# A change to a kernel

A Trainium2 kernel in raw Bass. Each change is traced through the code before it is run; then its result is given, and at the end why.

## The inputs

The reference program's inputs, by name, type and shape:

~~~text
x: float32 [32, 32, 256]
cond_2048: float32 [32, 256]
L0_cond_W_ih: float32 [256, 768]
L0_cond_W_hh: float32 [256, 768]
L0_cond_b_ih: float32 [768]
L0_cond_b_hh: float32 [768]
L1_cond_W_emb: float32 [256, 512]
L1_cond_b_emb: float32 [512]
L1_cond_g_norm: float32 [256]
L1_cond_W_qkv: float32 [256, 768]
L1_cond_g_q: float32 [16]
L1_cond_g_k: float32 [16]
L1_cond_W_out: float32 [256, 256]
~~~

## The kernel

This version passes the check below.

~~~python
from contextlib import ExitStack
import concourse.bass as bass
from concourse import mybir
F32 = mybir.dt.float32
BF16 = mybir.dt.bfloat16
ALU = mybir.AluOpType
ACT = mybir.ActivationFunctionType
AX = mybir.AxisListType
P = 128
B, T, D = 32, 32, 256
J = 4
C = D // J
A = D // P
G = 4
HEADS, DH = 16, 16
NT = B * T // P
BT = P // T
HC = P // DH
NB = 4
LAG_T, LAG_S, LAG_M, LAG_E, LAG_P, LAG_PV, LAG_O, LAG_Y = (NB + k for k in (0, 1, 2, 3, 3, 4, 4, 5))
turns = range(NT + LAG_Y + 1 + 1)
VW = BT * DH + BT
EPS = 1e-6
EMB_STEP = 3
WARM = 12
def due(i, lag):
    return 0 <= i - lag < NT
def batch(k):
    return slice(NB * k, NB * k + NB)
def build(nc, x, cond, w_ih, w_hh, b_ih, b_hh, w_emb, b_emb, g_norm, w_qkv, g_q, g_k, w_out, out, x1_dram):
    with ExitStack() as ctx:
        def sb(name, shape, dt=F32):
            return ctx.enter_context(nc.sbuf_tensor(name, shape, dt))
        def sem(name):
            return ctx.enter_context(nc.semaphore(name))
        X = sb("X", [P, T, C])
        Wih = sb("Wih", [P, A, 3 * D])
        Whh = sb("Whh", [P, A, 3 * D])
        Wemb = sb("Wemb", [P, A, 2 * D])
        Wqkv = sb("Wqkv", [P, A, 3 * D])
        Wout = sb("Wout", [P, A, D])
        bih = sb("bih", [1, 3 * D])
        bhh = sb("bhh", [1, 3 * D])
        bemb_jb = sb("bemb_jb", [P, 2, C])
        gnorm_jb = sb("gnorm_jb", [P, C])
        gq_p = sb("gq_p", [P, 1])
        gk_p = sb("gk_p", [P, 1])
        ident = sb("ident", [P, P])
        same_b = sb("same_b", [P, P])
        head_mask = sb("head_mask", [P, HC])
        ones3 = sb("ones3", [P, 32], BF16)
        bias3 = sb("bias3", [P, 4, D], BF16)
        bsum = sb("bsum", [1, 4, D])
        bhi = sb("bhi", [1, 4, D], BF16)
        blo = sb("blo", [1, 4, D])
        bmid = sb("bmid", [1, 4, D], BF16)
        warm = sb("warm", [P, 512])
        H = sb("H", [P, T + 1, C])
        hT = sb("hT", [P, 2, A, 32])
        condT = sb("condT", [P, A, 32])
        xT = sb("xT", [P, 2, A, 32])
        r_sb = sb("r_sb", [P, C])
        z_sb = sb("z_sb", [P, C])
        n_sb = sb("n_sb", [P, C])
        rh = sb("rh", [P, C])
        zh = sb("zh", [P, C])
        u_sb = sb("u_sb", [P, C])
        X1 = sb("X1", [P, T, C])
        sq_junk = sb("sq_junk", [P, 2, C])
        ssq = sb("ssq", [P, T])
        ms = sb("ms", [P, T])
        half = sb("half", [P, T])
        rms = sb("rms", [P, T])
        gain = sb("gain", [P, C])
        shift = sb("shift", [P, C])
        y0 = sb("y0", [P, C])
        y = sb("y", [P, C])
        yT = sb("yT", [P, A, B, T])
        x1tok = sb("x1tok", [P, NT, D])
        sq = sb("sq", [P, 2 * D])
        qk = sb("qk", [P, NT, 2 * D])
        qkss = sb("qkss", [P, NT, 2 * HEADS])
        qkms = sb("qkms", [P, NT, 2 * HEADS])
        qkinv = sb("qkinv", [P, NT, 2 * HEADS])
        qkr = sb("qkr", [P, NT, 2 * HEADS])
        qkn = sb("qkn", [P, 2, 2 * D])
        qT = sb("qT", [P, 2, A, P])
        kT = sb("kT", [P, A, P])
        kblk = sb("kblk", [P, 2, A, HC, P])
        vblk = sb("vblk", [P, 3, HEADS, VW])
        mx = sb("mx", [P, 2, HEADS])
        sm = sb("sm", [P, 3, HEADS, T])
        ex = sb("ex", [P, HEADS * T])
        pT = sb("pT", [P, 2, HEADS * T])
        rden = sb("rden", [P, 4, BT])
        on = sb("on", [P, BT, 2, 2, DH])
        oT = sb("oT", [P, 2, A, BT, T])
        fin = sb("fin", [P, 2, D])
        banks = [ctx.enter_context(nc.psum_tensor(f"bank{i}", [P, 512], F32)) for i in range(8)]
        psA = [banks[0][:, 0:3 * C], banks[1][:, 0:3 * C]]
        psZ = [banks[2][:, 0:C], banks[3][:, 0:C]]
        npre = banks[4][:, 0:C]
        psE = banks[7][:, 0:2 * C]
        psM = banks[6][:, 0:T]
        psQK = [banks[4], banks[5]]
        psV = banks[6]
        psT = banks[7]
        psS = [banks[0], banks[1]]
        psO = banks[2]
        psY = banks[3]
        d_cond, d_whh, d_wih, d_bias = sem("d_cond"), sem("d_whh"), sem("d_wih"), sem("d_bias")
        d_x = [sem(f"d_x{i}") for i in range(3)]
        d_emb, d_qkv, d_out_w, d_gqk = sem("d_emb"), sem("d_qkv"), sem("d_out_w"), sem("d_gqk")
        d_x1st, d_x1ld = sem("d_x1st"), sem("d_x1ld")
        d_res = [sem("d_res0"), sem("d_res1")]
        c_warm, c_condT = sem("c_warm"), sem("c_condT")
        c_same, c_ident, c_mask, c_ones3, c_bias = (sem(s) for s in ("c_same", "c_ident", "c_mask", "c_ones3", "c_bias"))
        c_gk, c_wout, c_v = sem("c_gk"), sem("c_wout"), sem("c_v")
        p_rh, p_Z = sem("p_rh"), sem("p_Z")
        a_r, a_z, a_n = sem("a_r"), sem("a_z"), sem("a_n")
        v_rh, v_npre, v_zh, v_u, v_h, v_hT, v_xT = (sem(s) for s in (
            "v_rh", "v_npre", "v_zh", "v_u", "v_h", "v_hT", "v_xT"))
        v_x1, a_ss, p_ss, v_ms, g_half, g_rms, v_y0, v_y, v_yT = (sem(s) for s in (
            "v_x1", "a_ss", "p_ss", "v_ms", "g_half", "g_rms", "v_y0", "v_y", "v_yT"))
        p_E, v_gs = sem("p_E"), sem("v_gs")
        p_qk, p_v, p_t, p_s, p_o, p_y = (sem(s) for s in ("p_qk", "p_v", "p_t", "p_s", "p_o", "p_y"))
        a_sq, a_qk, a_rr, a_q, a_k, a_kb, a_v, a_e = (sem(s) for s in (
            "a_sq", "a_qk", "a_rr", "a_q", "a_k", "a_kb", "a_v", "a_e"))
        g_qkn, v_ms2, v_inv, v_ss, v_kb, v_mx, v_sm, v_pT, v_rd, v_on, v_oT, v_fin = (sem(s) for s in (
            "g_qkn", "v_ms2", "v_inv", "v_ss", "v_kb", "v_mx", "v_sm", "v_pT", "v_rd", "v_on", "v_oT", "v_fin"))
        x_jb = x.rearrange("b t (j c) -> j b t c", j=J)
        x1_jb = x1_dram.rearrange("b t (j c) -> j b t c", j=J)
        cond_jb = cond.rearrange("b (j c) -> j b c", j=J)
        x1_tok = x1_dram.rearrange("(n b) t d -> (b t) n d", n=NT)
        out_tok = out.rearrange("(n b) t d -> n (b t) d", n=NT)
        def rows_T(w):
            return w.rearrange("(j a i) n -> a j i n", a=A, i=32)
        XCUT = [0, 4, 12, T]
        block = ctx.enter_context(nc.Block())
        @block.sync
        def _(sp):
            for j in range(J):
                sp.dma_start(H[32 * j:32 * j + 32, 0, :], cond_jb[j]).then_inc(d_cond, 16)
            for a in range(A):
                sp.dma_start(Whh[:, a, :], rows_T(w_hh)[a]).then_inc(d_whh, 16)
            for a in range(A):
                sp.dma_start(Wemb[:, a, :], rows_T(w_emb)[a]).then_inc(d_emb, 16)
            for j in range(J):
                jb = slice(32 * j, 32 * j + 32)
                sp.dma_start(gnorm_jb[jb, :], g_norm.rearrange("(j o c) -> j o c", j=J, o=1)[j].broadcast_to([32, C])).then_inc(d_emb, 16)
                sp.dma_start(bemb_jb[jb, :, :],
                             b_emb.rearrange("(s j o c) -> j o s c", j=J, s=2, o=1)[j].broadcast_to([32, 2, C])).then_inc(d_emb, 16)
            for a in range(A):
                sp.dma_start(Wqkv[:, a, :], rows_T(w_qkv)[a]).then_inc(d_qkv, 16)
                sp.dma_start(Wout[:, a, :], w_out[P * a:P * a + P, :]).then_inc(d_out_w, 16)
            for h in range(HC):
                sp.dma_start(gq_p[DH * h:DH * h + DH, :], g_q.rearrange("(d o) -> d o", o=1)).then_inc(d_gqk, 16)
                sp.dma_start(gk_p[DH * h:DH * h + DH, :], g_k.rearrange("(d o) -> d o", o=1)).then_inc(d_gqk, 16)
            for q in range(T // 8):
                sp.wait_ge(v_x1, 8 * q + 8)
                for j in range(J):
                    sp.dma_start(x1_jb[j][:, 8 * q:8 * q + 8, :], X1[32 * j:32 * j + 32, 8 * q:8 * q + 8, :]).then_inc(d_x1st, 16)
            sp.wait_ge(d_x1st, 16 * J * (T // 8))
            sp.dma_start(x1tok[:, :, :], x1_tok).then_inc(d_x1ld, 16)
            for n in range(NT):
                sp.wait_ge(v_fin, n + 1)
                sp.dma_start(out_tok[n], fin[:, n % 2, :]).then_inc(d_res[n % 2], 16)
            for k in range(2):
                sp.wait_ge(d_res[k], 16 * (NT // 2))
        @block.gpsimd
        def _(pool):
            pool.memset(ones3[:, :], 0.0).then_inc(c_ones3, 1)
            pool.wait_ge(c_ones3, 1)
            for r in range(3):
                pool.memset(ones3[32 * r:32 * r + 1, :], 1.0).then_inc(c_ones3, 1)
                pool.wait_ge(c_ones3, 2 + r)
            pool.memset(half[:, :], -0.5).then_inc(g_half, 1)
            pool.wait_ge(g_half, 1)
            pool.memset(same_b[:, :], 0.0).then_inc(c_same, 1)
            for k in range(J):
                pool.wait_ge(c_same, 1 + k)
                v = same_b[:, :].rearrange("p (j b) -> p j b", j=J)
                pool.affine_select(out=v, in_=v, compare_op=ALU.not_equal, fill=1.0, base=-32 * k,
                                   pattern=[[0, J], [-1, 32]], channel_multiplier=1).then_inc(c_same, 1)
            pool.wait_ge(c_same, 1 + J)
            pool.memset(ident[:, :], 0.0).then_inc(c_ident, 1)
            pool.wait_ge(c_ident, 1)
            pool.affine_select(out=ident[:, :], in_=ident[:, :], compare_op=ALU.not_equal, fill=1.0, base=0,
                               pattern=[[-1, P]], channel_multiplier=1).then_inc(c_ident, 1)
            pool.wait_ge(c_ident, 2)
            pool.memset(head_mask[:, :], 1.0).then_inc(c_mask, 1)
            pool.wait_ge(c_mask, 1)
            pool.affine_select(out=head_mask[:, :], in_=head_mask[:, :], compare_op=ALU.is_ge, fill=0.0, base=0,
                               pattern=[[-DH, HC]], channel_multiplier=1).then_inc(c_mask, 1)
            pool.wait_ge(c_mask, 2)
            pool.affine_select(out=head_mask[:, :], in_=head_mask[:, :], compare_op=ALU.is_ge, fill=0.0, base=DH - 1,
                               pattern=[[DH, HC]], channel_multiplier=-1).then_inc(c_mask, 1)
            pool.wait_ge(c_mask, 3)
            for k in range(3):
                pool.memset(vblk[:, k, :, :], 0.0).then_inc(c_v, 1)
                pool.wait_ge(c_v, k + 1)
            for b in range(BT):
                for k in range(3):
                    pool.memset(vblk[32 * b:32 * b + 32, k, :, BT * DH + b:BT * DH + b + 1], 1.0).then_inc(c_v, 1)
            pool.wait_ge(c_v, 3 + 3 * BT)
            for q in range(T // G):
                pool.wait_ge(v_ms, q + 1)
                pool.tensor_tensor(rms[:, G * q:G * q + G], ms[:, G * q:G * q + G], half[:, G * q:G * q + G],
                                   ALU.pow).then_inc(g_rms, 1)
            for n in range(NT):
                pool.wait_ge(a_rr, n // NB + 1)
                pool.wait_ge(a_qk, n + 1)
                if n >= 2:
                    pool.wait_ge(p_t, n - 1)
                pool.tensor_tensor(qkn[:, n % 2, :].rearrange("p (h d) -> p h d", d=DH),
                                   qk[:, n, :].rearrange("p (h d) -> p h d", d=DH),
                                   qkr[:, n, :].unsqueeze(2).broadcast_to([P, 2 * HEADS, DH]), ALU.mult).then_inc(g_qkn, 1)
        @block.scalar
        def _(act):
            act.dma_start(bih[:, :], b_ih.rearrange("(o n) -> o n", o=1)).then_inc(d_bias, 16)
            act.dma_start(bhh[:, :], b_hh.rearrange("(o n) -> o n", o=1)).then_inc(d_bias, 16)
            for part in range(3):
                for j in range(J):
                    s = slice(XCUT[part], XCUT[part + 1])
                    act.dma_start(X[32 * j:32 * j + 32, s, :], x_jb[j][:, s, :]).then_inc(d_x[part], 16)
                if part == 0:
                    for a in range(A):
                        act.dma_start(Wih[:, a, :], rows_T(w_ih)[a]).then_inc(d_wih, 16)
            def sum_squares(t):
                act.wait_ge(v_x1, t + 1)
                if t >= 2:
                    act.wait_ge(a_ss, t - 1)
                act.activation(sq_junk[:, t % 2, :], X1[:, t, :], ACT.Square, accum_out=ssq[:, t:t + 1]).then_inc(a_ss, 1)
            for t in range(T):
                act.wait_ge(p_rh, t + 1)
                if t >= 1:
                    act.wait_ge(v_rh, t)
                act.activation(r_sb[:, :], psA[t % 2][:, 0:C], ACT.Sigmoid).then_inc(a_r, 1)
                act.wait_ge(p_Z, t + 1)
                if t >= 1:
                    act.wait_ge(v_u, t)
                act.activation(z_sb[:, :], psZ[t % 2], ACT.Sigmoid).then_inc(a_z, 1)
                act.wait_ge(v_npre, t + 1)
                if t >= 1:
                    act.wait_ge(v_u, t)
                act.activation(n_sb[:, :], npre, ACT.Tanh).then_inc(a_n, 1)
                if t >= 1:
                    sum_squares(t - 1)
            sum_squares(T - 1)
            def squares(n):
                act.wait_ge(p_qk, n + 1)
                if n >= 1:
                    act.wait_ge(v_ss, n)
                act.activation(sq[:, :], psQK[n % 2][:, :], ACT.Square).then_inc(a_sq, 1)
                act.activation(qk[:, n, :], psQK[n % 2][:, :], ACT.Copy).then_inc(a_qk, 1)
            def roots(k):
                act.wait_ge(v_inv, k + 1)
                act.activation(qkr[:, batch(k), :], qkinv[:, batch(k), :], ACT.Sqrt).then_inc(a_rr, 1)
            def v_operand(n):
                act.wait_ge(p_v, n + 1)
                act.wait_ge(c_v, 3 + 3 * BT)
                if n >= 3:
                    act.wait_ge(p_o, n - 2)
                for b in range(BT):
                    rows = slice(32 * b, 32 * b + 32)
                    act.activation(vblk[rows, n % 3, :, DH * b:DH * b + DH],
                                   psV[rows, 0:D].rearrange("p (h d) -> p h d", d=DH), ACT.Copy).then_inc(a_v, 1)
            def k_T(n):
                act.wait_ge(p_t, n + 1)
                if n >= 1:
                    act.wait_ge(v_kb, n)
                    act.wait_ge(a_kb, (HC // 2) * n)
                act.activation(kT[:, :, :], psT[:, 2 * P:4 * P].rearrange("p (a t) -> p a t", a=A), ACT.Copy).then_inc(a_k, 1)
            def q_T(n):
                act.wait_ge(c_gk, 2)
                if n >= 2:
                    act.wait_ge(p_s, n - 1)
                act.activation(qT[:, n % 2, :, :], psT[:, 0:2 * P].rearrange("p (a t) -> p a t", a=A), ACT.Copy,
                               scale=gq_p[:, 0:1]).then_inc(a_q, 1)
                act.wait_ge(a_k, n + 1)
                for h in range(HC // 2):
                    act.activation(kblk[:, n % 2, :, h, :], kT[:, :, :], ACT.Copy,
                                   scale=head_mask[:, h:h + 1]).then_inc(a_kb, 1)
            def exps(n):
                act.wait_ge(v_sm, n + 1)
                if n >= 1:
                    act.wait_ge(v_pT, n)
                act.activation(ex[:, :], sm[:, n % 3, :, :].rearrange("p h k -> p (h k)"), ACT.Exp).then_inc(a_e, 1)
            for i in turns:
                if due(i, LAG_T):
                    k_T(i - LAG_T)
                if i < NT:
                    squares(i)
                if i % NB == NB - 1 and i < NT:
                    roots(i // NB)
                if due(i, LAG_E):
                    exps(i - LAG_E)
                if due(i, LAG_T):
                    q_T(i - LAG_T)
                if due(i, LAG_S):
                    v_operand(i - LAG_S)
        @block.vector
        def _(dve):
            dve.memset(warm[:, :], 0.0).then_inc(c_warm, 1)
            dve.wait_ge(d_bias, 32)
            dve.tensor_tensor(bsum[:, 0, :], bih[:, 0:D], bhh[:, 0:D], ALU.add).then_inc(c_bias, 1)
            dve.tensor_tensor(bsum[:, 3, :], bih[:, D:2 * D], bhh[:, D:2 * D], ALU.add).then_inc(c_bias, 1)
            dve.tensor_copy(bsum[:, 1, :], bhh[:, 2 * D:3 * D]).then_inc(c_bias, 1)
            dve.tensor_copy(bsum[:, 2, :], bih[:, 2 * D:3 * D]).then_inc(c_bias, 1)
            dve.wait_ge(c_bias, 4)
            dve.tensor_copy(bhi[:, :, :], bsum[:, :, :]).then_inc(c_bias, 1)
            dve.wait_ge(c_bias, 5)
            dve.tensor_tensor(blo[:, :, :], bsum[:, :, :], bhi[:, :, :], ALU.subtract).then_inc(c_bias, 1)
            dve.wait_ge(c_bias, 6)
            dve.tensor_copy(bmid[:, :, :], blo[:, :, :]).then_inc(c_bias, 1)
            dve.memset(bias3[:, :, :], 0.0).then_inc(c_bias, 1)
            dve.wait_ge(c_bias, 8)
            dve.tensor_copy(bias3[0:1, :, :], bhi[:, :, :]).then_inc(c_bias, 1)
            dve.tensor_copy(bias3[32:33, :, :], bmid[:, :, :]).then_inc(c_bias, 1)
            dve.tensor_tensor(bias3[64:65, :, :], blo[:, :, :], bmid[:, :, :], ALU.subtract).then_inc(c_bias, 1)
            def part_of(t):
                return 0 if t < XCUT[1] else 1 if t < XCUT[2] else 2
            def x_transpose(t):
                dve.wait_ge(d_x[part_of(t)], 16 * J)
                if t >= 2:
                    dve.wait_ge(p_Z, t - 1)
                dve.transpose(xT[:, t % 2, :, :].rearrange("p a b -> p (a b)"), X[:, t, :]).then_inc(v_xT, 1)
            dve.wait_ge(d_cond, 16 * J)
            dve.transpose(hT[:, 0, :, :].rearrange("p a b -> p (a b)"), H[:, 0, :]).then_inc(v_hT, 1)
            dve.transpose(condT[:, :, :].rearrange("p a b -> p (a b)"), H[:, 0, :]).then_inc(c_condT, 1)
            x_transpose(0)
            x_transpose(1)
            def residual(t):
                dve.wait_ge(v_h, t + 1)
                dve.tensor_tensor(X1[:, t, :], X[:, t, :], H[:, t + 1, :], ALU.add).then_inc(v_x1, 1)
            def mean_square(q):
                dve.wait_ge(p_ss, q + 1)
                dve.tensor_scalar(ms[:, G * q:G * q + G], psM[:, G * q:G * q + G], 1.0 / D, EPS,
                                  ALU.mult, ALU.add).then_inc(v_ms, 1)
            def norm(t):
                dve.wait_ge(g_rms, t // G + 1)
                dve.wait_ge(v_x1, t + 1)
                dve.wait_ge(v_gs, 3)
                dve.scalar_tensor_tensor(out=y0[:, :], in0=X1[:, t, :], scalar=rms[:, t:t + 1], in1=gain[:, :],
                                         op0=ALU.mult, op1=ALU.mult).then_inc(v_y0, 1)
                dve.wait_ge(v_y0, t + 1)
                dve.tensor_tensor(y[:, :], y0[:, :], shift[:, :], ALU.add).then_inc(v_y, 1)
                dve.wait_ge(v_y, t + 1)
                dve.transpose(yT[:, :, :, t], y[:, :]).then_inc(v_yT, 1)
            def conditioning():
                dve.wait_ge(d_emb, 16 * (A + 2 * J))
                dve.wait_ge(p_E, 1)
                dve.scalar_tensor_tensor(out=gain[:, :], in0=psE[:, 0:C], scalar=1.0, in1=bemb_jb[:, 0, :],
                                         op0=ALU.add, op1=ALU.add).then_inc(v_gs, 1)
                dve.tensor_tensor(shift[:, :], psE[:, C:2 * C], bemb_jb[:, 1, :], ALU.add).then_inc(v_gs, 1)
                dve.wait_ge(v_gs, 1)
                dve.tensor_tensor(gain[:, :], gain[:, :], gnorm_jb[:, :], ALU.mult).then_inc(v_gs, 1)
            LAG = G + 2
            for t in range(T):
                h_new = H[:, t + 1, :]
                dve.wait_ge(a_r, t + 1)
                dve.tensor_tensor(rh[:, :], psA[t % 2][:, C:2 * C], r_sb[:, :], ALU.mult).then_inc(v_rh, 1)
                dve.wait_ge(v_rh, t + 1)
                dve.tensor_tensor(npre, psA[t % 2][:, 2 * C:3 * C], rh[:, :], ALU.add).then_inc(v_npre, 1)
                dve.wait_ge(a_z, t + 1)
                dve.tensor_tensor(zh[:, :], z_sb[:, :], H[:, t, :], ALU.mult).then_inc(v_zh, 1)
                dve.wait_ge(a_n, t + 1)
                dve.scalar_tensor_tensor(out=u_sb[:, :], in0=z_sb[:, :], scalar=1.0, in1=n_sb[:, :],
                                         op0=ALU.subtract, op1=ALU.mult).then_inc(v_u, 1)
                dve.wait_ge(v_u, t + 1)
                dve.tensor_tensor(h_new, zh[:, :], u_sb[:, :], ALU.subtract).then_inc(v_h, 1)
                dve.wait_ge(v_h, t + 1)
                if t < T - 1:
                    dve.transpose(hT[:, (t + 1) % 2, :, :].rearrange("p a b -> p (a b)"), h_new).then_inc(v_hT, 1)
                residual(t)
                if t + 2 < T:
                    x_transpose(t + 2)
                if t == EMB_STEP:
                    conditioning()
                if t % G == 1 and t > G:
                    mean_square(t // G - 1)
                if t >= LAG + 1:
                    norm(t - LAG - 1)
            mean_square(T // G - 1)
            for t in range(T - LAG - 1, T):
                norm(t)
            dve.wait_ge(d_gqk, 16 * 2 * HC)
            dve.wait_ge(c_mask, 3)
            dve.wait_ge(c_ident, 2)
            dve.tensor_scalar(gq_p[:, :], gq_p[:, :], DH ** -0.5, None, ALU.mult).then_inc(c_gk, 1)
            dve.tensor_scalar(head_mask[:, :], head_mask[:, :], gk_p[:, 0:1], None, ALU.mult).then_inc(c_gk, 1)
            dve.wait_ge(d_out_w, 16 * A)
            for a in range(A):
                dve.tensor_tensor(Wout[:, a, P * a:P * a + P], Wout[:, a, P * a:P * a + P], ident[:, :],
                                  ALU.add).then_inc(c_wout, 1)
            def qk_sums(n):
                dve.wait_ge(a_sq, n + 1)
                dve.tensor_reduce(qkss[:, n, :], sq[:, :].rearrange("p (h d) -> p h d", d=DH), AX.X, ALU.add).then_inc(v_ss, 1)
            def inverses(k):
                dve.wait_ge(v_ss, NB * k + NB)
                dve.tensor_scalar(qkms[:, batch(k), :], qkss[:, batch(k), :], 1.0 / DH, EPS, ALU.mult, ALU.add).then_inc(v_ms2, 1)
                dve.wait_ge(v_ms2, k + 1)
                dve.reciprocal(qkinv[:, batch(k), :], qkms[:, batch(k), :]).then_inc(v_inv, 1)
            def k_blocks(n):
                dve.wait_ge(a_k, n + 1)
                dve.wait_ge(c_gk, 2)
                if n >= 2:
                    dve.wait_ge(p_s, n - 1)
                for h in range(HC // 2, HC):
                    last = dve.tensor_scalar(kblk[:, n % 2, :, h, :], kT[:, :, :], head_mask[:, h:h + 1], None, ALU.mult)
                last.then_inc(v_kb, 1)
            def softmax_shift(n):
                S = psS[n % 2][:, :].rearrange("p (h k) -> p h k", k=T)
                dve.wait_ge(p_s, n + 1)
                if n >= 2:
                    dve.wait_ge(v_sm, n - 1)
                dve.tensor_reduce(mx[:, n % 2, :], S, AX.X, ALU.max).then_inc(v_mx, 1)
                dve.wait_ge(v_mx, n + 1)
                if n >= 3:
                    dve.wait_ge(a_e, n - 2)
                dve.tensor_tensor(sm[:, n % 3, :, :], S, mx[:, n % 2, :].unsqueeze(2).broadcast_to([P, HEADS, T]),
                                  ALU.subtract).then_inc(v_sm, 1)
            def p_transpose(n):
                dve.wait_ge(a_e, n + 1)
                if n >= 2:
                    dve.wait_ge(p_o, n - 1)
                dve.transpose(pT[:, n % 2, :], ex[:, :]).then_inc(v_pT, 1)
            def o_norm(n):
                O = psO[:, 0:4 * VW].rearrange("p (c w) -> p c w", w=VW)
                dve.wait_ge(p_o, n + 1)
                dve.reciprocal(rden[:, :, :], O[:, :, BT * DH:VW]).then_inc(v_rd, 1)
                dve.wait_ge(v_rd, n + 1)
                for s in range(4):
                    last = dve.tensor_tensor(on[:, :, s // 2, s % 2, :],
                                             O[:, s, 0:BT * DH].rearrange("p (b d) -> p b d", d=DH),
                                             rden[:, s, :].unsqueeze(2).broadcast_to([P, BT, DH]), ALU.mult)
                last.then_inc(v_on, 1)
                dve.wait_ge(v_on, n + 1)
                if n >= 2:
                    dve.wait_ge(p_y, n - 1)
                for a in range(A):
                    last = dve.transpose(oT[:, n % 2, a, :, :],
                                         on[:, :, a, :, :].rearrange("p b s d -> p b (s d)"))
                last.then_inc(v_oT, 1)
            def last_residual(n):
                dve.wait_ge(p_y, n + 1)
                dve.wait_ge(d_x1ld, 16)
                if n >= 2:
                    dve.wait_ge(d_res[n % 2], 16 * (n // 2))
                dve.tensor_tensor(fin[:, n % 2, :], psY[:, 0:D], x1tok[:, n, :], ALU.add).then_inc(v_fin, 1)
            for i in turns:
                if due(i, LAG_T):
                    k_blocks(i - LAG_T)
                if i < NT:
                    qk_sums(i)
                if i % NB == NB - 1 and i < NT:
                    inverses(i // NB)
                if due(i, LAG_M):
                    softmax_shift(i - LAG_M)
                if due(i, LAG_P):
                    p_transpose(i - LAG_P)
                if due(i, LAG_O):
                    o_norm(i - LAG_O)
                if due(i, LAG_Y + 1):
                    last_residual(i - LAG_Y - 1)
        @block.tensor
        def _(pe):
            wih = Wih[:, :, :].rearrange("p a (g n) -> p a g n", g=3)
            whh = Whh[:, :, :].rearrange("p a (g n) -> p a g n", g=3)
            wemb = Wemb[:, :, :].rearrange("p a (g n) -> p a g n", g=2)
            def by_gate(ps):
                return ps.rearrange("p (g c) -> p g c", c=C)
            def tiles(ps, stationary, moving, start, stop):
                for j in range(J):
                    last = pe.matmul(ps[32 * j:32 * j + 32, :, :], stationary, moving[:, :, C * j:C * j + C],
                                     start=start, stop=stop, skip_group_check=True)
                return last
            def x_gates(t):
                pa, pz = by_gate(psA[t % 2]), by_gate(psZ[t % 2])
                if t >= 2:
                    pe.wait_ge(a_z, t - 1)
                    pe.wait_ge(v_npre, t - 1)
                tiles(pa, ones3[:, :], bias3[:, 0:3, :], True, False)
                tiles(pz, ones3[:, :], bias3[:, 3:4, :], True, False)
                pe.wait_ge(v_xT, t + 1)
                for a in range(A):
                    tiles(pa[:, 0::2, :], xT[:, t % 2, a, :], wih[:, a, 0::2, :], False, False)
                for a in range(A):
                    tiles(pz, xT[:, t % 2, a, :], wih[:, a, 1:2, :], False, False)
            def h_gates(t):
                pa, pz = by_gate(psA[t % 2]), by_gate(psZ[t % 2])
                pe.wait_ge(v_hT, t + 1)
                for a in range(A):
                    last = tiles(pa[:, 0:2, :], hT[:, t % 2, a, :], whh[:, a, 0::2, :], False, a == A - 1)
                last.then_inc(p_rh, 1)
                for a in range(A):
                    last = tiles(pz, hT[:, t % 2, a, :], whh[:, a, 1:2, :], False, a == A - 1)
                last.then_inc(p_Z, 1)
            pe.wait_ge(c_warm, 1)
            for k in range(WARM):
                pe.matmul(psY[:, :], warm[:, 0:P], warm[:, :], start=True, stop=True, skip_group_check=True)
            pe.wait_ge(c_ones3, 4)
            pe.wait_ge(c_bias, 11)
            pe.wait_ge(d_wih, 16 * A)
            x_gates(0)
            pe.wait_ge(d_whh, 16 * A)
            for t in range(T):
                h_gates(t)
                if t == EMB_STEP:
                    pe.wait_ge(c_condT, 1)
                    pe.wait_ge(d_emb, 16 * (A + 2 * J))
                    for a in range(A):
                        last = tiles(by_gate(psE), condT[:, a, :], wemb[:, a, :, :], a == 0, a == A - 1)
                    last.then_inc(p_E, 1)
                if t + 1 < T:
                    x_gates(t + 1)
                if t % G == 0 and t > 0:
                    q = t // G - 1
                    if q == 0:
                        pe.wait_ge(c_same, 1 + J)
                    pe.wait_ge(a_ss, G * q + G)
                    if q >= 1:
                        pe.wait_ge(v_ms, q)
                    pe.matmul(psM[:, G * q:G * q + G], same_b[:, :], ssq[:, G * q:G * q + G],
                              start=True, stop=True, skip_group_check=True).then_inc(p_ss, 1)
            q = T // G - 1
            pe.wait_ge(a_ss, T)
            pe.wait_ge(v_ms, q)
            pe.matmul(psM[:, G * q:G * q + G], same_b[:, :], ssq[:, G * q:G * q + G],
                      start=True, stop=True, skip_group_check=True).then_inc(p_ss, 1)
            def project(n):
                if n == 0:
                    pe.wait_ge(d_qkv, 16 * A)
                    pe.wait_ge(v_yT, T)
                if n >= 2:
                    pe.wait_ge(a_qk, n - 1)
                for a in range(A):
                    toks = yT[:, a, BT * n:BT * n + BT, :].rearrange("p b t -> p (b t)")
                    last = pe.matmul(psQK[n % 2][:, :], toks, Wqkv[:, a, 0:2 * D], start=(a == 0), stop=(a == A - 1))
                last.then_inc(p_qk, 1)
            def project_v(n):
                if n >= 1:
                    pe.wait_ge(a_v, BT * n)
                for a in range(A):
                    toks = yT[:, a, BT * n:BT * n + BT, :].rearrange("p b t -> p (b t)")
                    last = pe.matmul(psV[:, 0:D], toks, Wqkv[:, a, 2 * D:3 * D], start=(a == 0), stop=(a == A - 1))
                last.then_inc(p_v, 1)
            def transposes(n):
                pe.wait_ge(g_qkn, n + 1)
                if n >= 1:
                    pe.wait_ge(a_q, n)
                for c in range(4):
                    last = pe.transpose(psT[:, P * c:P * c + P], qkn[:, n % 2, P * c:P * c + P], ident[:, :])
                last.then_inc(p_t, 1)
            def scores(n):
                pe.wait_ge(a_q, n + 1)
                pe.wait_ge(a_kb, (HC // 2) * (n + 1))
                pe.wait_ge(v_kb, n + 1)
                if n >= 2:
                    pe.wait_ge(v_sm, n - 1)
                for a in range(A):
                    for b in range(BT):
                        cols = slice(32 * b, 32 * b + 32)
                        last = pe.matmul(psS[n % 2][cols, D * a:D * a + D].rearrange("p (h k) -> p h k", k=T),
                                         qT[:, n % 2, a, cols], kblk[:, n % 2, a, :, cols], start=True, stop=True)
                last.then_inc(p_s, 1)
            def attend(n):
                pe.wait_ge(v_pT, n + 1)
                pe.wait_ge(a_v, BT * (n + 1))
                if n >= 1:
                    pe.wait_ge(v_on, n)
                for cs in range(4):
                    for g in range(4):
                        h = 8 * (cs // 2) + 2 * g + cs % 2
                        last = pe.matmul(psO[32 * g:32 * g + 32, VW * cs:VW * cs + VW], pT[:, n % 2, T * h:T * h + T],
                                         vblk[:, n % 3, h, :], start=True, stop=True)
                last.then_inc(p_o, 1)
            def out_project(n):
                pe.wait_ge(v_oT, n + 1)
                pe.wait_ge(c_wout, A)
                if n >= 1:
                    pe.wait_ge(v_fin, n)
                for a in range(A):
                    last = pe.matmul(psY[:, 0:D], oT[:, n % 2, a, :, :].rearrange("p b t -> p (b t)"), Wout[:, a, :],
                                     start=(a == 0), stop=(a == A - 1))
                last.then_inc(p_y, 1)
            pe.wait_ge(c_ident, 2)
            for i in turns:
                if due(i, LAG_T):
                    transposes(i - LAG_T)
                if i < NT:
                    project(i)
                if due(i, LAG_PV):
                    attend(i - LAG_PV)
                if due(i, LAG_Y):
                    out_project(i - LAG_Y)
                if due(i, LAG_S):
                    project_v(i - LAG_S)
                    scores(i - LAG_S)
_INS = ["x", "cond_2048", "L0_cond_W_ih", "L0_cond_W_hh", "L0_cond_b_ih", "L0_cond_b_hh", "L1_cond_W_emb",
        "L1_cond_b_emb", "L1_cond_g_norm", "L1_cond_W_qkv", "L1_cond_g_q", "L1_cond_g_k", "L1_cond_W_out"]
def kernel(**inputs):
    import numpy as _np
    import concourse.bacc as _bacc
    from concourse import mybir as _mybir
    from concourse.bass_utils import run_bass_kernel_spmd as _run
    nc = _bacc.Bacc("TRN2", target_bir_lowering=False, num_devices=1)
    arrays, args = {}, []
    for name in _INS:
        a = _np.ascontiguousarray(inputs[name])
        arrays[f"in_{name}_dram"] = a
        args.append(nc.dram_tensor(f"in_{name}_dram", a.shape, _mybir.dt.from_np(a.dtype), kind="ExternalInput").ap())
    args.append(nc.dram_tensor("out_0_dram", (B, T, D), F32, kind="ExternalOutput").ap())
    args.append(nc.dram_tensor("x1_scratch", (B, T, D), F32, kind="Internal").ap())
    build(nc, *args)
    r = _run(nc, [arrays], core_ids=[0])
    return r.results[0]["out_0_dram"]
~~~

## The check

Each version is built for the chip and then run in the instruction-level simulator with its race detector on. The run must end, and the outputs must be finite and agree with the reference within bounds. A version can fail by a data race, a semaphore race, a deadlock, NaN or inf, wrong values, a read of memory that it has not written, or a refusal by the build. The simulator fills memory that was never written with NaN and refuses most reads of bytes that still belong to an earlier tile.

## Change 1, to the kernel above

~~~diff
--- before.py
+++ after.py
@@ -16,13 +16,15 @@
 NT = B * T // P
 BT = P // T
 HC = P // DH
+heads_of_act, heads_of_dve, heads_of_pool = range(0, 5), range(5, 6), range(6, HC)
 NB = 4
-LAG_T, LAG_S, LAG_M, LAG_E, LAG_P, LAG_PV, LAG_O, LAG_Y = (NB + k for k in (0, 1, 2, 3, 3, 4, 4, 5))
-turns = range(NT + LAG_Y + 1 + 1)
+LAG_S, LAG_P, LAG_Y = 1, 2, 3
+turns = range(NT + LAG_Y)
 VW = BT * DH + BT
 EPS = 1e-6
 EMB_STEP = 3
 WARM = 12
+WARM_NORM = 5
 def due(i, lag):
     return 0 <= i - lag < NT
 def batch(k):
@@ -73,8 +75,8 @@
         rms = sb("rms", [P, T])
         gain = sb("gain", [P, C])
         shift = sb("shift", [P, C])
-        y0 = sb("y0", [P, C])
-        y = sb("y", [P, C])
+        y0 = sb("y0", [P, G, C])
+        y = sb("y", [P, G, C])
         yT = sb("yT", [P, A, B, T])
         x1tok = sb("x1tok", [P, NT, D])
         sq = sb("sq", [P, 2 * D])
@@ -87,13 +89,14 @@
         qT = sb("qT", [P, 2, A, P])
         kT = sb("kT", [P, A, P])
         kblk = sb("kblk", [P, 2, A, HC, P])
-        vblk = sb("vblk", [P, 3, HEADS, VW])
+        vblk = sb("vblk", [P, NT, HEADS, VW])
+        v_counts = sb("v_counts", [P, BT])
         mx = sb("mx", [P, 2, HEADS])
-        sm = sb("sm", [P, 3, HEADS, T])
+        sm = sb("sm", [P, 2, HEADS, T])
         ex = sb("ex", [P, HEADS * T])
         pT = sb("pT", [P, 2, HEADS * T])
         rden = sb("rden", [P, 4, BT])
-        on = sb("on", [P, BT, 2, 2, DH])
+        o_n = sb("o_n", [P, BT, HEADS // 4, DH])
         oT = sb("oT", [P, 2, A, BT, T])
         fin = sb("fin", [P, 2, D])
         banks = [ctx.enter_context(nc.psum_tensor(f"bank{i}", [P, 512], F32)) for i in range(8)]
@@ -115,7 +118,7 @@
         d_res = [sem("d_res0"), sem("d_res1")]
         c_warm, c_condT = sem("c_warm"), sem("c_condT")
         c_same, c_ident, c_mask, c_ones3, c_bias = (sem(s) for s in ("c_same", "c_ident", "c_mask", "c_ones3", "c_bias"))
-        c_gk, c_wout, c_v = sem("c_gk"), sem("c_wout"), sem("c_v")
+        c_gk, c_wout, c_v, c_vc = sem("c_gk"), sem("c_wout"), sem("c_v"), sem("c_vc")
         p_rh, p_Z = sem("p_rh"), sem("p_Z")
         a_r, a_z, a_n = sem("a_r"), sem("a_z"), sem("a_n")
         v_rh, v_npre, v_zh, v_u, v_h, v_hT, v_xT = (sem(s) for s in (
@@ -126,8 +129,8 @@
         p_qk, p_v, p_t, p_s, p_o, p_y = (sem(s) for s in ("p_qk", "p_v", "p_t", "p_s", "p_o", "p_y"))
         a_sq, a_qk, a_rr, a_q, a_k, a_kb, a_v, a_e = (sem(s) for s in (
             "a_sq", "a_qk", "a_rr", "a_q", "a_k", "a_kb", "a_v", "a_e"))
-        g_qkn, v_ms2, v_inv, v_ss, v_kb, v_mx, v_sm, v_pT, v_rd, v_on, v_oT, v_fin = (sem(s) for s in (
-            "g_qkn", "v_ms2", "v_inv", "v_ss", "v_kb", "v_mx", "v_sm", "v_pT", "v_rd", "v_on", "v_oT", "v_fin"))
+        g_qkn, g_kb, v_ms2, v_inv, v_ss, v_kb, v_mx, v_sm, v_pT, v_rd, v_on, v_oT, v_fin = (sem(s) for s in (
+            "g_qkn", "g_kb", "v_ms2", "v_inv", "v_ss", "v_kb", "v_mx", "v_sm", "v_pT", "v_rd", "v_on", "v_oT", "v_fin"))
         x_jb = x.rearrange("b t (j c) -> j b t c", j=J)
         x1_jb = x1_dram.rearrange("b t (j c) -> j b t c", j=J)
         cond_jb = cond.rearrange("b (j c) -> j b c", j=J)
@@ -196,18 +199,23 @@
             pool.affine_select(out=head_mask[:, :], in_=head_mask[:, :], compare_op=ALU.is_ge, fill=0.0, base=DH - 1,
                                pattern=[[DH, HC]], channel_multiplier=-1).then_inc(c_mask, 1)
             pool.wait_ge(c_mask, 3)
-            for k in range(3):
+            for b in range(BT):
+                pool.memset(v_counts[32 * b:32 * b + 32, :], 0.0).then_inc(c_vc, 1)
+                pool.wait_ge(c_vc, 2 * b + 1)
+                pool.memset(v_counts[32 * b:32 * b + 32, b:b + 1], 1.0).then_inc(c_vc, 1)
+                pool.wait_ge(c_vc, 2 * b + 2)
+            def v_zeros(k):
                 pool.memset(vblk[:, k, :, :], 0.0).then_inc(c_v, 1)
-                pool.wait_ge(c_v, k + 1)
-            for b in range(BT):
-                for k in range(3):
-                    pool.memset(vblk[32 * b:32 * b + 32, k, :, BT * DH + b:BT * DH + b + 1], 1.0).then_inc(c_v, 1)
-            pool.wait_ge(c_v, 3 + 3 * BT)
+                pool.wait_ge(c_v, 2 * k + 1)
+                v = vblk[:, k, :, BT * DH:VW]
+                pool.tensor_copy(v, v_counts[:, :].unsqueeze(1).broadcast_to([P, HEADS, BT])).then_inc(c_v, 1)
+                pool.wait_ge(c_v, 2 * k + 2)
             for q in range(T // G):
+                v_zeros(q)
                 pool.wait_ge(v_ms, q + 1)
                 pool.tensor_tensor(rms[:, G * q:G * q + G], ms[:, G * q:G * q + G], half[:, G * q:G * q + G],
                                    ALU.pow).then_inc(g_rms, 1)
-            for n in range(NT):
+            def qk_scale(n):
                 pool.wait_ge(a_rr, n // NB + 1)
                 pool.wait_ge(a_qk, n + 1)
                 if n >= 2:
@@ -215,6 +223,19 @@
                 pool.tensor_tensor(qkn[:, n % 2, :].rearrange("p (h d) -> p h d", d=DH),
                                    qk[:, n, :].rearrange("p (h d) -> p h d", d=DH),
                                    qkr[:, n, :].unsqueeze(2).broadcast_to([P, 2 * HEADS, DH]), ALU.mult).then_inc(g_qkn, 1)
+            def k_blocks(n):
+                pool.wait_ge(a_k, n + 1)
+                pool.wait_ge(c_gk, 2)
+                if n >= 2:
+                    pool.wait_ge(p_s, n - 1)
+                for h in heads_of_pool:
+                    pool.tensor_scalar(kblk[:, n % 2, :, h, :], kT[:, :, :], head_mask[:, h:h + 1], None, ALU.mult).then_inc(g_kb, 1)
+            qk_scale(0)
+            for i in turns:
+                if i + 1 < NT:
+                    qk_scale(i + 1)
+                if due(i, 0):
+                    k_blocks(i)
         @block.scalar
         def _(act):
             act.dma_start(bih[:, :], b_ih.rearrange("(o n) -> o n", o=1)).then_inc(d_bias, 16)
@@ -258,47 +279,44 @@
                 act.activation(qkr[:, batch(k), :], qkinv[:, batch(k), :], ACT.Sqrt).then_inc(a_rr, 1)
             def v_operand(n):
                 act.wait_ge(p_v, n + 1)
-                act.wait_ge(c_v, 3 + 3 * BT)
-                if n >= 3:
-                    act.wait_ge(p_o, n - 2)
+                act.wait_ge(c_v, 2 * n + 2)
                 for b in range(BT):
                     rows = slice(32 * b, 32 * b + 32)
-                    act.activation(vblk[rows, n % 3, :, DH * b:DH * b + DH],
+                    act.activation(vblk[rows, n, :, DH * b:DH * b + DH],
                                    psV[rows, 0:D].rearrange("p (h d) -> p h d", d=DH), ACT.Copy).then_inc(a_v, 1)
             def k_T(n):
                 act.wait_ge(p_t, n + 1)
                 if n >= 1:
-                    act.wait_ge(v_kb, n)
-                    act.wait_ge(a_kb, (HC // 2) * n)
+                    act.wait_ge(v_kb, len(heads_of_dve) * n)
+                    act.wait_ge(g_kb, len(heads_of_pool) * n)
+                    act.wait_ge(a_kb, len(heads_of_act) * n)
                 act.activation(kT[:, :, :], psT[:, 2 * P:4 * P].rearrange("p (a t) -> p a t", a=A), ACT.Copy).then_inc(a_k, 1)
             def q_T(n):
-                act.wait_ge(c_gk, 2)
                 if n >= 2:
                     act.wait_ge(p_s, n - 1)
+                act.wait_ge(a_k, n + 1)
+                for h in heads_of_act:
+                    act.activation(kblk[:, n % 2, :, h, :], kT[:, :, :], ACT.Copy,
+                                   scale=head_mask[:, h:h + 1]).then_inc(a_kb, 1)
                 act.activation(qT[:, n % 2, :, :], psT[:, 0:2 * P].rearrange("p (a t) -> p a t", a=A), ACT.Copy,
                                scale=gq_p[:, 0:1]).then_inc(a_q, 1)
-                act.wait_ge(a_k, n + 1)
-                for h in range(HC // 2):
-                    act.activation(kblk[:, n % 2, :, h, :], kT[:, :, :], ACT.Copy,
-                                   scale=head_mask[:, h:h + 1]).then_inc(a_kb, 1)
             def exps(n):
                 act.wait_ge(v_sm, n + 1)
                 if n >= 1:
                     act.wait_ge(v_pT, n)
-                act.activation(ex[:, :], sm[:, n % 3, :, :].rearrange("p h k -> p (h k)"), ACT.Exp).then_inc(a_e, 1)
+                act.activation(ex[:, :], sm[:, n % 2, :, :].rearrange("p h k -> p (h k)"), ACT.Exp).then_inc(a_e, 1)
+            for n in range(NT):
+                squares(n)
+                if n % NB == NB - 1:
+                    roots(n // NB)
+                v_operand(n)
+            act.wait_ge(c_gk, 2)
             for i in turns:
-                if due(i, LAG_T):
-                    k_T(i - LAG_T)
-                if i < NT:
-                    squares(i)
-                if i % NB == NB - 1 and i < NT:
-                    roots(i // NB)
-                if due(i, LAG_E):
-                    exps(i - LAG_E)
-                if due(i, LAG_T):
-                    q_T(i - LAG_T)
+                if due(i, 0):
+                    k_T(i)
+                    q_T(i)
                 if due(i, LAG_S):
-                    v_operand(i - LAG_S)
+                    exps(i - LAG_S)
         @block.vector
         def _(dve):
             dve.memset(warm[:, :], 0.0).then_inc(c_warm, 1)
@@ -341,12 +359,27 @@
                 dve.wait_ge(g_rms, t // G + 1)
                 dve.wait_ge(v_x1, t + 1)
                 dve.wait_ge(v_gs, 3)
-                dve.scalar_tensor_tensor(out=y0[:, :], in0=X1[:, t, :], scalar=rms[:, t:t + 1], in1=gain[:, :],
+                dve.scalar_tensor_tensor(out=y0[:, 0, :], in0=X1[:, t, :], scalar=rms[:, t:t + 1], in1=gain[:, :],
                                          op0=ALU.mult, op1=ALU.mult).then_inc(v_y0, 1)
                 dve.wait_ge(v_y0, t + 1)
-                dve.tensor_tensor(y[:, :], y0[:, :], shift[:, :], ALU.add).then_inc(v_y, 1)
+                dve.tensor_tensor(y[:, 0, :], y0[:, 0, :], shift[:, :], ALU.add).then_inc(v_y, 1)
                 dve.wait_ge(v_y, t + 1)
-                dve.transpose(yT[:, :, :, t], y[:, :]).then_inc(v_yT, 1)
+                dve.transpose(yT[:, :, :, t], y[:, 0, :]).then_inc(v_yT, 1)
+            def norm_group(q):
+                s, first = slice(G * q, G * q + G), G * q
+                wide = [P, G, C]
+                dve.wait_ge(g_rms, q + 1)
+                dve.wait_ge(v_x1, first + G)
+                dve.wait_ge(v_gs, 3)
+                dve.wait_ge(v_yT, first)
+                dve.tensor_tensor(y0[:, :, :], X1[:, s, :], rms[:, s].unsqueeze(2).broadcast_to(wide), ALU.mult).then_inc(v_y0, 1)
+                dve.wait_ge(v_y0, first + 1)
+                dve.tensor_tensor(y[:, :, :], y0[:, :, :], gain[:, :].unsqueeze(1).broadcast_to(wide), ALU.mult).then_inc(v_y, 1)
+                dve.wait_ge(v_y, first + 1)
+                dve.tensor_tensor(y0[:, :, :], y[:, :, :], shift[:, :].unsqueeze(1).broadcast_to(wide), ALU.add).then_inc(v_y0, G - 1)
+                dve.wait_ge(v_y0, first + G)
+                for k in range(G):
+                    dve.transpose(yT[:, :, :, first + k], y0[:, k, :]).then_inc(v_yT, 1)
             def conditioning():
                 dve.wait_ge(d_emb, 16 * (A + 2 * J))
                 dve.wait_ge(p_E, 1)
@@ -379,11 +412,11 @@
                     conditioning()
                 if t % G == 1 and t > G:
                     mean_square(t // G - 1)
-                if t >= LAG + 1:
+                if t >= LAG + 1 and t - LAG - 1 < T - 2 * G:
                     norm(t - LAG - 1)
+            norm_group(T // G - 2)
             mean_square(T // G - 1)
-            for t in range(T - LAG - 1, T):
-                norm(t)
+            norm_group(T // G - 1)
             dve.wait_ge(d_gqk, 16 * 2 * HC)
             dve.wait_ge(c_mask, 3)
             dve.wait_ge(c_ident, 2)
@@ -406,9 +439,8 @@
                 dve.wait_ge(c_gk, 2)
                 if n >= 2:
                     dve.wait_ge(p_s, n - 1)
-                for h in range(HC // 2, HC):
-                    last = dve.tensor_scalar(kblk[:, n % 2, :, h, :], kT[:, :, :], head_mask[:, h:h + 1], None, ALU.mult)
-                last.then_inc(v_kb, 1)
+                for h in heads_of_dve:
+                    dve.tensor_scalar(kblk[:, n % 2, :, h, :], kT[:, :, :], head_mask[:, h:h + 1], None, ALU.mult).then_inc(v_kb, 1)
             def softmax_shift(n):
                 S = psS[n % 2][:, :].rearrange("p (h k) -> p h k", k=T)
                 dve.wait_ge(p_s, n + 1)
@@ -416,9 +448,9 @@
                     dve.wait_ge(v_sm, n - 1)
                 dve.tensor_reduce(mx[:, n % 2, :], S, AX.X, ALU.max).then_inc(v_mx, 1)
                 dve.wait_ge(v_mx, n + 1)
-                if n >= 3:
-                    dve.wait_ge(a_e, n - 2)
-                dve.tensor_tensor(sm[:, n % 3, :, :], S, mx[:, n % 2, :].unsqueeze(2).broadcast_to([P, HEADS, T]),
+                if n >= 2:
+                    dve.wait_ge(a_e, n - 1)
+                dve.tensor_tensor(sm[:, n % 2, :, :], S, mx[:, n % 2, :].unsqueeze(2).broadcast_to([P, HEADS, T]),
                                   ALU.subtract).then_inc(v_sm, 1)
             def p_transpose(n):
                 dve.wait_ge(a_e, n + 1)
@@ -430,39 +462,37 @@
                 dve.wait_ge(p_o, n + 1)
                 dve.reciprocal(rden[:, :, :], O[:, :, BT * DH:VW]).then_inc(v_rd, 1)
                 dve.wait_ge(v_rd, n + 1)
-                for s in range(4):
-                    last = dve.tensor_tensor(on[:, :, s // 2, s % 2, :],
-                                             O[:, s, 0:BT * DH].rearrange("p (b d) -> p b d", d=DH),
-                                             rden[:, s, :].unsqueeze(2).broadcast_to([P, BT, DH]), ALU.mult)
-                last.then_inc(v_on, 1)
+                dve.tensor_tensor(o_n[:, :, :, :].rearrange("p b c d -> p c b d"),
+                                  O[:, :, 0:BT * DH].rearrange("p c (b d) -> p c b d", d=DH),
+                                  rden[:, :, :].unsqueeze(3).broadcast_to([P, 4, BT, DH]), ALU.mult).then_inc(v_on, 1)
                 dve.wait_ge(v_on, n + 1)
                 if n >= 2:
                     dve.wait_ge(p_y, n - 1)
                 for a in range(A):
-                    last = dve.transpose(oT[:, n % 2, a, :, :],
-                                         on[:, :, a, :, :].rearrange("p b s d -> p b (s d)"))
-                last.then_inc(v_oT, 1)
+                    dve.transpose(oT[:, n % 2, a, :, :],
+                                  o_n[:, :, 2 * a:2 * a + 2, :].rearrange("p b s d -> p b (s d)")).then_inc(v_oT, 1)
             def last_residual(n):
                 dve.wait_ge(p_y, n + 1)
-                dve.wait_ge(d_x1ld, 16)
+                if n == 0:
+                    dve.wait_ge(d_x1ld, 16)
                 if n >= 2:
                     dve.wait_ge(d_res[n % 2], 16 * (n // 2))
                 dve.tensor_tensor(fin[:, n % 2, :], psY[:, 0:D], x1tok[:, n, :], ALU.add).then_inc(v_fin, 1)
+            for n in range(NT):
+                qk_sums(n)
+                if n % NB == NB - 1:
+                    inverses(n // NB)
             for i in turns:
-                if due(i, LAG_T):
-                    k_blocks(i - LAG_T)
-                if i < NT:
-                    qk_sums(i)
-                if i % NB == NB - 1 and i < NT:
-                    inverses(i // NB)
-                if due(i, LAG_M):
-                    softmax_shift(i - LAG_M)
                 if due(i, LAG_P):
                     p_transpose(i - LAG_P)
-                if due(i, LAG_O):
-                    o_norm(i - LAG_O)
-                if due(i, LAG_Y + 1):
-                    last_residual(i - LAG_Y - 1)
+                if due(i, 0):
+                    k_blocks(i)
+                if due(i, LAG_S):
+                    softmax_shift(i - LAG_S)
+                if due(i, LAG_P):
+                    o_norm(i - LAG_P)
+                if due(i, LAG_Y):
+                    last_residual(i - LAG_Y)
         @block.tensor
         def _(pe):
             wih = Wih[:, :, :].rearrange("p a (g n) -> p a g n", g=3)
@@ -554,8 +584,9 @@
                 last.then_inc(p_t, 1)
             def scores(n):
                 pe.wait_ge(a_q, n + 1)
-                pe.wait_ge(a_kb, (HC // 2) * (n + 1))
-                pe.wait_ge(v_kb, n + 1)
+                pe.wait_ge(a_kb, len(heads_of_act) * (n + 1))
+                pe.wait_ge(v_kb, len(heads_of_dve) * (n + 1))
+                pe.wait_ge(g_kb, len(heads_of_pool) * (n + 1))
                 if n >= 2:
                     pe.wait_ge(v_sm, n - 1)
                 for a in range(A):
@@ -573,10 +604,10 @@
                     for g in range(4):
                         h = 8 * (cs // 2) + 2 * g + cs % 2
                         last = pe.matmul(psO[32 * g:32 * g + 32, VW * cs:VW * cs + VW], pT[:, n % 2, T * h:T * h + T],
-                                         vblk[:, n % 3, h, :], start=True, stop=True)
+                                         vblk[:, n, h, :], start=True, stop=True)
                 last.then_inc(p_o, 1)
             def out_project(n):
-                pe.wait_ge(v_oT, n + 1)
+                pe.wait_ge(v_oT, A * (n + 1))
                 pe.wait_ge(c_wout, A)
                 if n >= 1:
                     pe.wait_ge(v_fin, n)
@@ -584,19 +615,21 @@
                     last = pe.matmul(psY[:, 0:D], oT[:, n % 2, a, :, :].rearrange("p b t -> p (b t)"), Wout[:, a, :],
                                      start=(a == 0), stop=(a == A - 1))
                 last.then_inc(p_y, 1)
+            for k in range(WARM_NORM):
+                pe.matmul(psY[:, :], warm[:, 0:P], warm[:, :], start=True, stop=True, skip_group_check=True)
+            for n in range(NT):
+                project(n)
+                project_v(n)
             pe.wait_ge(c_ident, 2)
             for i in turns:
-                if due(i, LAG_T):
-                    transposes(i - LAG_T)
-                if i < NT:
-                    project(i)
-                if due(i, LAG_PV):
-                    attend(i - LAG_PV)
+                if due(i, 0):
+                    transposes(i)
+                if due(i, LAG_S):
+                    scores(i - LAG_S)
+                if due(i, LAG_P):
+                    attend(i - LAG_P)
                 if due(i, LAG_Y):
                     out_project(i - LAG_Y)
-                if due(i, LAG_S):
-                    project_v(i - LAG_S)
-                    scores(i - LAG_S)
 _INS = ["x", "cond_2048", "L0_cond_W_ih", "L0_cond_W_hh", "L0_cond_b_ih", "L0_cond_b_hh", "L1_cond_W_emb",
         "L1_cond_b_emb", "L1_cond_g_norm", "L1_cond_W_qkv", "L1_cond_g_q", "L1_cond_g_k", "L1_cond_W_out"]
 def kernel(**inputs):
~~~

### Trace

1. Hunks in order.
- Constants: `heads_of_act` 0–4, `heads_of_dve` 5, `heads_of_pool` 6–7; lags become 1, 2, 3; `turns` = range(11); `WARM_NORM` = 5.
- Buffers: `y0`, `y` become [P, G, C]; `vblk` goes to NT = 8 slots; `v_counts` is new; `sm` drops to 2 slots; `on` becomes `o_n`.
- Semaphores: `c_vc` and `g_kb` are new.
- Pool: `v_counts` setup, `v_zeros(q)` inside the rms loop, `qk_scale`, `k_blocks`.
- ACT: `v_operand` loses its `p_o` wait; `k_T` and `q_T` use new counts; squares, roots and v_operand move into a loop ahead of attention.
- DVE: `norm` uses slot 0, new `norm_group`, split norm schedule, smaller k_blocks, two-slot `sm`, single-instruction o_norm, `v_oT` counted per transpose.
- PE: new waits in `scores`, `vblk[:, n]`, `v_oT` at A*(n+1), five warm matmuls on `psY`, projections moved ahead.

2. Space. `vblk` is 8*16*68*4 = 34816 B per partition, 21760 B more than before; `y0` and `y` add 1536 B, and `sm` gives back 2048 B. Adding the declared buffers gives about 193,000 B, against roughly 208 KiB (212,992 B) usable by the Trainium skill's SBUF page. The margin is about 19 KiB, so space does not refuse the build.

3. Pool setup. For each b, `v_counts[32*b:32*b+32, :]` is zeroed, `c_vc` is awaited at 2b+1, the one is written, and 2b+2 is awaited. `v_zeros(k)` does a memset (count 2k+1), waits, copies (2k+2), waits. Slots 0 to 7 end at 16. The reader `act.wait_ge(c_v, 2 * n + 2)` matches slot n. Each V slot is written once by ACT and never reused, so the removed `p_o` wait protected a reuse that no longer exists.

4. Which tokens go through `norm`? LAG = G + 2 = 6. The condition is `t >= 7` and `t - 7 < T - 2 * G` = 24. Thus t = 7 runs norm(0), t = 30 runs norm(23), and t = 31 runs none. Each call gives one increment to each of `v_y0`, `v_y` and `v_yT`, leaving all three at 24. The remaining tokens 24..31 belong to norm_group(6) and norm_group(7), so none is missed.

5. First group, q = 6, first = 24.
- `dve.wait_ge(g_rms, q + 1)` needs 7. mean_square(6) ran at t = 29 (29 % 4 = 1, 29 // 4 - 1 = 6), and Pool's rms follows it. Met.
- `dve.wait_ge(v_yT, first)` needs 24. Met by the 24 norm transposes; this also frees `y` and `y0` slot 0.
- The first multiply takes `v_y0` to 25; the wait needs 25.
- The second multiply, `.then_inc(v_y, 1)`, takes `v_y` from 24 to 25; `dve.wait_ge(v_y, first + 1)` needs 25. Met.
- The add, `.then_inc(v_y0, G - 1)`, takes `v_y0` to 28; the wait needs 28. Met.
- Four transposes take `v_yT` to 28.
The add overwrites `y0` only after the multiply reading it has signalled `v_y`, so that reuse is ordered.

6. Second group, q = 7, first = 28. Between the groups, mean_square(7) waits for `p_ss` 8. PE supplies it after `a_ss` 32 and `v_ms` 7, both reachable, so this point passes. Pool then brings `g_rms` to 8.
- `v_yT` needs 28 and is 28.
- The first multiply takes `v_y0` from 28 to 29; the wait needs 29. Met.
- The second multiply takes `v_y` from 25 to 26. The next wait is `dve.wait_ge(v_y, first + 1)`, which needs 29.
Is there another increment of `v_y`? Norm supplies 24, and the only other `then_inc(v_y, ...)` is this one, run once per group. `v_y0` is topped up by G - 1 through the add, but `v_y` receives no such top-up. Its final total is 24 + 2 = 26, three short of 29.

7. Consequence on the other queues. DVE stops before the shift add of group 7, so `v_yT` stays at 28. PE reaches `project(0)` and holds at `pe.wait_ge(v_yT, T)`, needing 32. ACT holds in `squares(0)` at `p_qk` 1. Pool holds in `qk_scale(0)` at `a_rr` 1, which needs `v_inv` from a DVE instruction beyond the stuck wait. SP can finish its x1 transfers, then holds at `v_fin` 1. No queue can raise `v_y`.

8. Could something fail earlier? The warm matmuls write bank 3, which was `psZ[1]`. Its last ACT read is the sigmoid at t = 31. PE has passed `pe.wait_ge(a_ss, T)`; that count requires sum_squares(31), which waited `v_x1` 32. This follows h of step 31, whose DVE chain waited `a_z` 32. The read is complete, so there is no bank conflict there.

9. `psM` and `psV` share bank 6, and `npre` and `psQK[0]` share bank 4. The projections lie behind `v_yT` 32, which follows all those DVE reads, and the tanh reads precede `v_u`. These accesses are ordered, and in this version the projections are never reached.

10. New operands. `rms[:, s].unsqueeze(2)` broadcast over C, and gain and shift broadcast over G, are SBUF reads of three dimensions with the partition in dim 0. `X1[:, s]` for group 7 was written by residuals 28..31, covered by `dve.wait_ge(v_x1, first + G)` = 32. In o_norm the output has partition plus c, b, d, and only one tensor input is in PSUM, within the skill's PSUM limit for VectorE. Pool's new k_blocks touches SBUF only.

11. Later counts, briefly. `g_kb` rises by 2 per tile, `a_kb` by 5 and `v_kb` by 1, and k_T and scores use the same lengths. `v_oT` rises by A per tile and is awaited at A*(n+1). With two `sm` slots, writing tile n waits `a_e` n - 1, which covers the exp of tile n - 2. No second cycle shows, though none of these lines runs.

12. Weighing. The stall is arithmetic and independent of timing: group 7 needs `v_y` 29 while the program provides 26 in total. Everything met before it is ordered and legal on the printed lines. The forecast is a deadlock, with DVE waiting for ever in norm_group(7) and the other engines waiting behind it.

Verdict before the run: it deadlocks (chance of passing: 2 in 100).

### Result

The version deadlocked.

~~~text
DeadlockException: Deadlock detected!
simulate(): machine quiescent with 42 timeline(s) still parked — deadlock:
  core 0 I-111: parked on SemWait { wait: SyncWait { sync_type: semaphore, id: 175, ant_name: Some("v_fin"), wait_mode: sem_ge_imm, wait_value: Some(1), wait_reg: None }, receive_overhead_ns: 0 }
  core 0 I-1703: parked on SemWait { wait: SyncWait { sync_type: semaphore, id: 145, ant_name: Some("v_y"), wait_mode: sem_ge_imm, wait_value: Some(29), wait_reg: None }, receive_overhead_ns: 11 }
  core 0 I-235: parked on SemWait { wait: SyncWait { sync_type: semaphore, id: 157, ant_name: Some("a_rr"), wait_mode: sem_ge_imm, wait_value: Some(1), wait_reg: None }, receive_overhead_ns: 8 }
  core 0 I-3387: parked on SemWait { wait: SyncWait { sync_type: semaphore, id: 146, ant_name: Some("v_yT"), wait_mode: sem_ge_imm, wait_value: Some(32), wait_reg: None }, receive_overhead_ns: 29 }
[cut]
~~~

## Trying a fix

Steps 6 and 7 found it: the message parks one wait on `v_y` at 29, which is `first + 1` in `norm_group(7)`, while the total is 26; the parked `v_fin` 1, `a_rr` 1 and `v_yT` 32 follow from it. The repair must make each group's gain multiply count `G` tokens.

~~~diff
--- before.py
+++ after.py
@@ -375,6 +375,6 @@
                 dve.tensor_tensor(y0[:, :, :], X1[:, s, :], rms[:, s].unsqueeze(2).broadcast_to(wide), ALU.mult).then_inc(v_y0, 1)
                 dve.wait_ge(v_y0, first + 1)
-                dve.tensor_tensor(y[:, :, :], y0[:, :, :], gain[:, :].unsqueeze(1).broadcast_to(wide), ALU.mult).then_inc(v_y, 1)
-                dve.wait_ge(v_y, first + 1)
+                dve.tensor_tensor(y[:, :, :], y0[:, :, :], gain[:, :].unsqueeze(1).broadcast_to(wide), ALU.mult).then_inc(v_y, G)
+                dve.wait_ge(v_y, first + G)
                 dve.tensor_tensor(y0[:, :, :], y[:, :, :], shift[:, :].unsqueeze(1).broadcast_to(wide), ALU.add).then_inc(v_y0, G - 1)
                 dve.wait_ge(v_y0, first + G)
~~~

With `G` = 4, `v_y` goes 24, 28, 32, and the two waits ask for 28 and 32, each met only by its own multiply. `v_y0` and `v_yT` also end at 32, so `project(0)` can start. No space is added. The risk lies in the attention loops, which now run for the first time: their turn order, the shared `g_kb`, `v_kb` and `a_kb` counts and the two `sm` slots all recount without a cycle. Chance of passing: 92 in 100.

The patched version passed the check.

The run confirms that `v_y` now reaches every wait and that the attention part, reached for the first time, passes in the simulator; the patched version was not run on a chip. The patch cures the fault and gives up nothing of the change. "The repair must make each group's gain multiply count `G` tokens" overstates: lowering the threshold to one step per group, 25 and then 26, would also close it.

## Why change 1 failed

The deciding rule is the code's own arithmetic: a wait for at least a count is never met when the count exceeds the sum of all increments. Before the change every token went through `norm`, which paired one increment with the threshold `t + 1`. A chip would hang too (not run). The Trainium skill's page on debugging hangs lists unsatisfiable semaphore waits as a usual cause.

The trace in hindsight. The forecast of a deadlock was right. Steps 6 and 7 decided it and hold: the message confirms the shortfall of step 6 and the parked waits of PE, Pool and SP in step 7; ACT's wait is not among the printed ones and likely lies in the cut part.

The patched version changes only the `v_y` lines, so its pass settles in the simulator the doubts of steps 8 to 11 about bank reuse, the new operands and the later counts.

To carry over. When a per-item routine is replaced by a grouped one that reuses its counting semaphores, total the increments of each semaphore over two successive groups and compare with both thresholds. The first group can pass with a count that falls short only at the second.
